# A change to a kernel

A Trainium2 kernel in raw Bass. Each change is traced through the code before it is run; then its result is given, and at the end why.

## The inputs

The reference program's inputs, by name, type and shape:

~~~text
x: float32 [2, 256, 128]
ctx_1024: float32 [2, 512, 128]
mask_BxSxS2_bk1: bool [2, 256, 512]
L0_attn_ln1_g: float32 [128]
L0_attn_ln1_b: float32 [128]
L0_attn_ln_g: float32 [128]
L0_attn_ln_b: float32 [128]
L0_attn_w1_w: float32 [128, 128]
L0_attn_w1_b: float32 [128]
L0_attn_v1_w: float32 [128, 128]
L0_attn_v1_b: float32 [128]
L0_attn_w2_w: float32 [128, 128]
L0_attn_w2_b: float32 [128]
L0_attn_conv_w: float32 [128, 1, 3]
L0_attn_dt_w: float32 [128, 128]
L0_attn_dt_b: float32 [128]
L0_attn_Bp_w: float32 [128, 16]
L0_attn_Bp_b: float32 [16]
L0_attn_Cp_w: float32 [128, 16]
L0_attn_Cp_b: float32 [16]
L0_attn_A_log: float32 [128, 16]
L0_attn_D_p: float32 [128]
L0_attn_ln2_g: float32 [128]
L0_attn_ln2_b: float32 [128]
L0_attn_ff1_w: float32 [128, 384]
L0_attn_ff1_b: float32 [384]
L0_attn_ff2_w: float32 [384, 128]
L0_attn_ff2_b: float32 [128]
L0_xattn_cos: float32 [512, 32]
L0_xattn_sin: float32 [512, 32]
L0_xattn_ln_lat_g: float32 [128]
L0_xattn_ln_lat_b: float32 [128]
L0_xattn_ln_ctx_g: float32 [128]
L0_xattn_ln_ctx_b: float32 [128]
L0_xattn_Wq: float32 [128, 1024]
L0_xattn_Wkv: float32 [128, 2048]
L0_xattn_Wo: float32 [1024, 128]
L0_xattn_bo: float32 [128]
L0_ffn_router_w: float32 [8, 128]
L0_ffn_expert_w1: float32 [8, 512, 128]
L0_ffn_expert_w2: float32 [8, 128, 512]
L1_attn_Wd_q_w: float32 [128, 64]
L1_attn_Wd_q_b: float32 [64]
L1_attn_Wu_q_w: float32 [64, 128]
L1_attn_Wu_q_b: float32 [128]
L1_attn_Wq_r_w: float32 [64, 128]
L1_attn_Wq_r_b: float32 [128]
L1_attn_Wk_r_w: float32 [128, 128]
L1_attn_Wk_r_b: float32 [128]
L1_attn_Wd_kv_w: float32 [128, 64]
L1_attn_Wd_kv_b: float32 [64]
L1_attn_Wu_k_w: float32 [64, 128]
L1_attn_Wu_k_b: float32 [128]
L1_attn_Wu_v_w: float32 [64, 128]
L1_attn_Wu_v_b: float32 [128]
L1_attn_Wo_w: float32 [128, 128]
L1_attn_Wo_b: float32 [128]
L1_xattn_Wq: float32 [128, 16, 8]
L1_xattn_bq: float32 [16, 8]
L1_xattn_Wk: float32 [128, 16, 8]
L1_xattn_bk: float32 [16, 8]
L1_xattn_Wv: float32 [128, 16, 8]
L1_xattn_bv: float32 [16, 8]
L1_xattn_Wo: float32 [16, 8, 128]
L1_xattn_bo: float32 [128]
L1_ffn_gate_w: float32 [32, 128]
L1_ffn_e_bias: float32 [32]
L1_ffn_up_w: float32 [32, 64, 128]
L1_ffn_down_w: float32 [32, 128, 64]
L1_ffn_shared_up_w: float32 [256, 128]
L1_ffn_shared_down_w: float32 [128, 256]
~~~

## The kernel

This version passes the check below. Parts that the changes do not touch are left out, as marked.

~~~python
from contextlib import ExitStack
import numpy as np
from concourse import mybir
P = 128
D = 128
B, T = 2, 256
N = B * T
NJ = N // P
CS = 512
NC_TILES = B * CS // P
STATE = 16
GD = P // STATE
NG = D // GD
H = 16
# ... lines 15 to 44 left out
def program(nc, a, out):
# ... lines 46 to 48 left out
    with ctx:
# ... lines 50 to 116 left out
        xT = sb("xT", [P, N])
# ... lines 118 to 215 left out
        S = {k: sem(k) for k in (
# ... lines 217 to 219 left out
            "spread_d", "spread_x", "dA_done", "dBx_done", "scan_done", "hC_done", "y_ps",
# ... lines 221 to 225 left out
            "dn0_acc", "stored",
            "cdown_ps", "cdown_done", "qk_ps", "qk_done", "va_ps", "va_done",
            "kx_ps", "kx_done", "vx_ps", "vx_done", "mask_done",
            "g1_ps", "g1_exp", "cmb_done", "cmbT_ps", "cms_done", "up1_ps", "relu_done", "cb_ps",
            "h1_done", "sq_done", "y1_ps", "ones",
            "scratch", "x_stack", "x_zero0", "x_zero1", "fours_pool", "fours_dve", "fours_act", "nm_ps", "ones_col", "sel_k", "a_k_parts",
            "x_k_parts")}
        for L in "ax":
            for k in ("q_parts", "spread_ps", "spread", "smax_ps",
                      "redmax", "mT_ps", "nm_done", "nm_stack0", "nm_stack1", "s_ps", "e_exp",
                      "e_used", "o_sb",
                      "oT_ps", "o_norm", "aT_ps", "aT_done", "y_ps"):
                S[f"{L}_{k}"] = sem(f"{L}_{k}")
        def tiles_of(name):
            return NC_TILES if name == "ctx" else NJ // B if name in HALVES else NJ
        def normed_tiles(name, j=None):
            tiles = [tiles_of(n) for n in NORMS[:NORMS.index(name) + 1]]
            return sum(tiles) if j is None else sum(tiles[:-1]) + j + 1
        def own(eng, chain):
            count = [0]
            def link(ins, beside=None):
                count[0] += 1
                at = count[0]
                ins.then_inc(chain, 1)
                if beside:
                    beside()
                eng.wait_ge(chain, at)
            return link
        ORDER = ([(0, 0), (0, 1), (1, 0), (1, 1), (2, 0), (3, 0), (2, 1), (3, 1)]
                 + [(q, i) for i in (2, 3) for q in range(4)])
        QUADS = ([(0, 0, 1), (0, 0, 2), (0, 1, 1), (0, 1, 2), (1, 0, 1), (0, 2, 1), (1, 1, 1), (1, 2, 1)]
                 + [(0, 2, 2)] + [(1, i, 2) for i in range(PARTS)]
                 + [(kind, i, q) for q in (3, 0) for kind in range(2) for i in range(PARTS)])
        QUAD_SEMS = {1: ("second_quads", 1), 2: ("late_quads", 1), 3: ("second_quads", 2), 0: ("late_quads", 2)}
# ... lines 260 to 266 stand in the diff
        def heads_of(L, k):
            b, i = divmod(k, H // GROUP[L])
            return b, GROUP[L] * i
        def row_steps(L):
            return 2 * GROUP[L] * KEYS[L] // 512
        def row_of(L, m):
            k, i = divmod(m, row_steps(L))
            b, h = heads_of(L, k)
            return b, i % 2, h + i // 2 * (512 // KEYS[L])
        def first_slots(L):
            slots = []
            for m in range(AHEAD[L]):
# ... lines 279 to 285 stand in the diff
            slots, m, last = [], AHEAD[L], groups(L)
            k = sum(kind == "max" for kind, _ in first_slots(L))
            for n in range(B * (H // 4) * KEYS[L] // P):
# ... lines 289 to 300 stand in the diff
            first = first_slots(L)
            cycle = FIRST_BANKS[L]
            banks = [cycle[i % len(cycle)] for i in range(len(first))]
            if L == "x":
                banks[-2:] = [6, 7]
            return ([(None, s, bank) for s, bank in zip(first, banks)]
                    + [(n, s, 6 + i % 2) for i, (n, s) in enumerate(later_slots(L))])
        def first_banks(L):
            return [(s, bank) for n, s, bank in placed_slots(L) if n is None]
        def slots_beside(L, n):
            return [(s, bank) for at, s, bank in placed_slots(L) if at == n]
        def before_in_bank(L, slot):
            placed = placed_slots(L)
            at = [s for _, s, _ in placed].index(slot)
            same = [s for n, s, bank in placed[:at] if bank == placed[at][2]]
            return same[-1] if same else None
        UP1 = (2, 3, 0, 1)
        FF_BANKS = (0, 3, 5)
        K_FIRST = 9
        def key_banks(n):
            return ((6, 7), (6, 7), (4, 3), (1, 2), (6, 7), (4, 3), (6, 7), (5, 2))[n] if n < 8 else (7, 6)
        NU = (SH + C1) // 2
        def hidden(b, u):
            return hsh[:, b, :] if u == 0 else hh[:, b, u - 1, :]
        UNITS = [(x, None) for x in range(E0 // 2)] + [(x, b) for b in range(B) for x in range(E0 // 2, E0)]
        NU0, WHOLE = len(UNITS), E0 // 2
        def tiles0(k):
            b = UNITS[k][1]
            return range(NJ) if b is None else range(2 * b, 2 * b + 2)
        def cols0(k):
            b = UNITS[k][1]
            return slice(0, N) if b is None else slice(b * T, (b + 1) * T)
        def ups0(k):
            return F0 * k if k <= WHOLE else F0 * WHOLE + F0 // 2 * (k - WHOLE)
        def up_bank0(k, c):
            return (F0 * k + c) % 3 if k < WHOLE else (1, 0)[c]
        def hidden0(k, c):
            return eh0[:, k % 2, c, :] if k < WHOLE else eh0_half[:, k % 2, c, :]
        def down_bank0(k):
            return 5 + k % 2 if k < WHOLE else (5, 2)[k % 2]
        def pair(bank, i):
            return ps[:, bank, i * T:(i + 1) * T]
        FRONT = ({"xT": pair(4, 0), "cdown": pair(4, 1), "kr": pair(6, 0), "ks": pair(6, 1),
                  "ku": pair(3, 0), "qr": pair(7, 0), "qs": pair(7, 1), "qu": pair(4, 0)},
                 {"xT": pair(5, 0), "cdown": pair(5, 1), "kr": pair(0, 0), "ks": pair(0, 1),
                  "ku": pair(7, 0), "qr": pair(6, 0), "qs": pair(6, 1), "qu": pair(5, 0)})
        def spread_bank(n):
            return (6, 3)[n % 2] if n < H // 2 else (3, 6)[n % 2]
        NM0 = {"a": 0, "x": groups("a")}
        def half(t, b):
            return t[:, b * NJ // B:(b + 1) * NJ // B, :].rearrange("p j d -> p (j d)")
# ... lines 352 to 359 stand in the diff
            at = k * T if CHAIN_BANKS[L][b] == (7, 7) else 0
            return ps[:, CHAIN_BANKS[L][b][k], at:at + T]
# ... lines 362 to 370 stand in the diff
            sp.wait_ge(S[f"x_zero{half}"], 2 - half)
            for c in range(PARTS * PARTS):
                sp.dma_start(ks["x"][DH * c:DH * c + DH, heads, :],
                             scr_kx[P // 2 * half:P // 2 * half + P // 2, c // PARTS, :]
                             .rearrange("(h d) t -> d h t", d=DH)).then_inc(S["x_stack"], 16)
            sp.dma_start(ks["x"][STACK:ROWS, heads, :], ones_rows[:, heads, :]
                         ).then_inc(S["x_stack"], 16)
        @block.sync
        def _(sp):
            sp.dma_start(x[:], a["x"]).then_inc(ld["x"], 16)
            sp.dma_start(rowv[:], a["rowv"].partition_broadcast(P)).then_inc(ld["rowv"], 16)
            sp.dma_start(vec[:], a["vec"]).then_inc(ld["vec"], 16)
            sp.dma_start(ident[:], a["ident"]).then_inc(ld["ident"], 16)
            sp.dma_start(w_mix[:], a["w_mix"]).then_inc(ld["mix"], 16)
            sp.dma_start(sel_g[:], a["sel_g"]).then_inc(ld["sel"], 16)
            sp.dma_start(sel_y[:], a["sel_y"]).then_inc(ld["sel"], 16)
            sp.dma_start(cx[:], a["cx"]).then_inc(ld["cx"], 16)
            sp.dma_start(w_ff[:], a["w_ff"]).then_inc(ld["ff"], 16)
            sp.dma_start(w_x1[:], a["w_x1"]).then_inc(ld["x1"], 16)
            sp.dma_start(rope0[:], a["rope0"]).then_inc(ld["rope0"], 16)
            sp.dma_start(w_x0[:], a["w_x0"]).then_inc(ld["x0"], 16)
            sp.dma_start(neg_i[:], a["neg_i"]).then_inc(ld["mask"], 16)
            sp.dma_start(w_r0[:], a["w_r0"]).then_inc(ld["e0"], 16)
            sp.dma_start(w_a1[:], a["w_a1"]).then_inc(ld["a1"], 16)
            sp.dma_start(w_u1[:], a["w_u1"]).then_inc(ld["a1"], 16)
            sp.dma_start(rope1[:], a["rope1"]).then_inc(ld["a1"], 16)
            sp.dma_start(w_g1[:], a["w_g1"]).then_inc(ld["e1"], 16)
            sp.dma_start(w_sh[:], a["w_sh"]).then_inc(ld["e1"], 16)
            sp.dma_start(eb[:], a["eb"].partition_broadcast(P)).then_inc(ld["e1"], 16)
            for kind, i, q in QUADS:
                name, turn = QUAD_SEMS[q]
                if turn == 2:
                    sp.wait_ge(S[name], 16 * 2 * PARTS)
# ... lines 404 to 448 left out
        def _(pool):
# ... lines 450 to 557 left out
            def minus_parts(L, k):
                m, done = k % 2, S[f"{L}_nm_done"]
                src, parts = nm[0:GROUP[L], m, :], nmp[0:GROUP[L], m, :, :]
# ... lines 561 to 563 left out
                nc.gpsimd.tensor_copy(parts[:, 0, :], src).then_inc(done, 1)
                pool.wait_ge(done, PARTS * k + 1)
                link(nc.gpsimd.tensor_tensor(src, src, parts[:, 0, :], ALU.subtract))
                nc.gpsimd.tensor_copy(parts[:, 1, :], src).then_inc(done, 1)
                pool.wait_ge(done, PARTS * k + 2)
                nc.gpsimd.tensor_tensor(parts[:, 2, :], src, parts[:, 1, :], ALU.subtract
# ... lines 570 to 611 left out
        def _(act):
            link = own(act, act_own)
            def to_cols(dst, bank, ready, done, scale=None, bias=None, n=1):
                act.wait_ge(S[ready], n)
# ... lines 616 to 627 left out
            to_cols(xT[:], 0, "xT_ps", "xT_done", v("ln_g"), v("ln_b"), 1)
# ... lines 629 to 659 left out
            def evac0(c, kind):
# ... lines 661 to 666 left out
                elif kind in ("v0", "v1"):
# ... lines 668 to 684 left out
            to_cols(xT[:], 0, "xT_ps", "xT_done", v("ln2_g"), v("ln2_b"), 2)
# ... lines 686 to 690 left out
            to_cols(xT[:], 0, "xT_ps", "xT_done", v("lat_g"), v("lat_b"), 3)
# ... lines 692 to 709 left out
            to_cols(xT[:], 0, "xT_ps", "xT_done", n=4)
# ... lines 711 to 721 left out
            def front_cols(b):
                act.wait_ge(S["xT_ps"], 5 + b)
                nc.scalar.activation(xT[:, b * T:(b + 1) * T], FRONT[b]["xT"], ACT.Copy
# ... lines 725 to 748 left out
                nc.scalar.activation(ex1[:, n % 3, :].rearrange("p (r n) -> p r n", r=2),
                                     ps[:, 2 * (n % 2):2 * (n % 2) + 2, :], ACT.Exp, scale=scale
                                     ).then_inc(S[f"{L}_e_exp"], 1)
            def attend_a():
                def spread(n):
                    kind, b, f = SPREADS[n]
                    act.wait_ge(S["a_spread_ps"], n + 1)
                    bank = spread_bank(n)
                    four = ps[:, bank:bank + 2, :].rearrange("p a (h t) -> p (a h) t", h=2)
                    if kind == "q":
                        ins = nc.scalar.activation(qs[:, b, 4 * f:4 * f + 4, :], four, ACT.Copy)
                    else:
                        ins = nc.scalar.activation(ks["a"][:, 4 * f:4 * f + 4, b * T:(b + 1) * T], four,
                                                   ACT.Identity, bias=ones_col[:])
                    ins.then_inc(S["a_spread"], 1)
                act.wait_ge(S["ones_col"], 1)
                gather_four(0)
                for n in range(6):
                    spread(n)
                front_cols(1)
                spread(6)
                spread(7)
                front_latent(1)
                minus_max("a", 0, dict(first_banks("a"))["max", 0])
                set_table(ACT.Exp)
                gather_four(1)
                for n in range(8, 16):
                    spread(n)
                minus_max("a", 1, dict(first_banks("a"))["max", 1])
                for n in range(B * (H // 4) * KEYS["a"] // P):
                    exp_late("a", n)
                    for (kind, i), bank in slots_beside("a", n - 1) if n else ():
                        if kind == "max":
# ... lines 782 to 788 stand in the diff
                act.wait_ge(S["x_spread_ps"], n + 1)
                nc.scalar.activation(qs[:, b, h:h + 2, :],
                                     ps[:, bank, :].rearrange("p (h t) -> p h t", h=2), ACT.Copy
                                     ).then_inc(S["x_spread"], 1)
            def minus_max(L, k, bank):
                act.wait_ge(S[f"{L}_mT_ps"], k + 1)
                if k >= 2:
                    act.wait_ge(S[f"{L}_nm_done"], PARTS * (k - 1))
                nc.scalar.activation(nm[0:GROUP[L], k % 2, :], ps[0:GROUP[L], bank, 0:T], ACT.Copy,
                                     scale=-1.0).then_inc(S["nm_ps"], 1)
            def attend_x():
                for n in spreads_x(-1):
                    spread_x(n, 4 + n % 2)
                for (kind, i), bank in slots_beside("x", None):
                    if kind == "max":
                        minus_max("x", i, bank)
                        continue
                    for n in spreads_x(i):
                        spread_x(n, 4 + n % 2)
                    if i == SECOND["xT"]:
                        half_cols("a", 1)
                for n in range(B * (H // 4) * KEYS["x"] // P):
                    exp_late("x", n)
# ... lines 812 to 817 stand in the diff
                        half_cols("x", 0)
                    if n == BESIDE["x"]["router"] + 1:
                        gate_exp(0)
            def attended_cols(L, b):
                act.wait_ge(S[f"{L}_aT_ps"], b + 1)
                nc.scalar.activation(aoT1[:, b * T:(b + 1) * T], chain(L, b, 0), ACT.Copy
                                     ).then_inc(S[f"{L}_aT_done"], 1)
            def half_cols(L, b):
                act.wait_ge(S["xT_ps"], 7 + 2 * "ax".index(L) + b)
                nc.scalar.activation(xT[:, b * T:(b + 1) * T], chain(L, b, 0), ACT.Copy
                                     ).then_inc(S["xT_done"], 1)
            def gate_exp(b):
                act.wait_ge(S["g1_ps"], b + 1)
                nc.scalar.activation(lg1[:, 0, 2 * b:2 * b + 2],
                                     chain("x", b, 1)[:, 0:2 * E1].rearrange("p (j e) -> p j e", j=2),
                                     ACT.Exp, scale=-1.0).then_inc(S["g1_exp"], 1)
            def relu(b, u):
                i = NU * b + u
                act.wait_ge(S["up1_ps"], i + 1)
                nc.scalar.activation(rl[:, i % 4, :], ps[:, UP1[i % 4], :], ACT.Relu
                                     ).then_inc(S["relu_done"], 1)
            def square(b, u):
                i = NU * b + u
                act.wait_ge(S["relu_done"], i + 1)
                nc.scalar.activation(hidden(b, u), rl[:, i % 4, :], ACT.Square
                                     ).then_inc(S["sq_done"], 1)
            attend_a()
            attend_x()
            for u in range(NU):
                relu(0, u)
                if u == 0:
                    attended_cols("x", 1)
                if u == XT_AFTER:
                    half_cols("x", 1)
# ... lines 852 to 860 left out
        def _(dve):
# ... lines 862 to 886 left out
            def split(src, parts, rest, done, before=0, op=None, by=None):
                if op is None:
                    nc.vector.tensor_copy(parts[0], src).then_inc(done, 1)
                    dve.wait_ge(done, before + 1)
                    link(nc.vector.tensor_tensor(rest, src, parts[0], ALU.subtract))
                else:
                    nc.vector.tensor_scalar(parts[0], src, by, None, op).then_inc(done, 1)
                    dve.wait_ge(done, before + 1)
                    link(nc.vector.scalar_tensor_tensor(rest, src, by, parts[0], op, ALU.subtract))
                nc.vector.tensor_copy(parts[1], rest).then_inc(done, 1)
                dve.wait_ge(done, before + 2)
                nc.vector.tensor_tensor(parts[2], rest, parts[1], ALU.subtract).then_inc(done, 1)
# ... lines 899 to 960 left out
            for s in range(NG):
                dve.wait_ge(S["spread_x"], s + 1)
# ... lines 963 to 993 left out
            def add_and_norm(bank, ready, n, res, name, meanwhile=None):
                dve.wait_ge(S[ready], n)
# ... lines 996 to 1131 left out
            def row_max(L, m, bank):
                b, q, h = row_of(L, m)
                heads = 512 // KEYS[L]
# ... lines 1135 to 1157 left out
            def kept(L, n):
                nk = KEYS[L] // P
                if n % nk == nk - 1:
                    i = n // nk
                    b, g = divmod(i, H // 4)
                    dve.wait_ge(S[f"{L}_e_used"], n + 1)
                    nc.vector.tensor_copy(og[:, g, b * T:(b + 1) * T], ps[:, 4 + i % 2, 0:T]
                                          ).then_inc(S[f"{L}_o_sb"], 1)
            def a_summed(b):
                dve.wait_ge(S["a_y_ps"], b + 1)
                dve.wait_ge(S["res_ready"], 4)
                link(nc.vector.tensor_tensor(half(summed, b), chain("a", b, 1),
                                             half(resid, b), ALU.add))
                statistics(f"post3_{b}", summed[:, 2 * b:2 * b + 2, :])
            def a_scaled(b):
                scaled(f"post3_{b}", summed[:, 2 * b:2 * b + 2, :], x[:, 2 * b:2 * b + 2, :])
            def attend_a():
                for (kind, i), bank in slots_beside("a", None):
                    if kind != "row":
                        continue
                    row_max("a", i, bank)
                    if i == 1:
                        front_scaled(1)
                    if i == 7:
                        rotated(1, "k")
                        rotated(1, "q")
                        gather_four("qa", 1, 0)
                dve.wait_ge(S["va_ps"], 1)
                dve.wait_ge(S["ones"], 2)
                nc.vector.tensor_tensor(
                    values_of("a"), ps[:, 0, :].rearrange("p (j h d) -> p j h d", j=NJ, h=H),
                    rv4("Wu_v_b").rearrange("p j (h d) -> p j h d", h=H), ALU.add
                ).then_inc(S["va_done"], 1)
                for n in range(B * (H // 4) * KEYS["a"] // P):
                    for (kind, i), bank in slots_beside("a", n):
                        if kind == "row":
# ... lines 1194 to 1204 stand in the diff
                dve.wait_ge(S["qk_ps"], 13 + b)
                split(chain("a", b, 1), [parts1["qx"][:, i, cols] for i in range(3)],
                      cv[:, 0, cols], S["x_q_parts"], PARTS * b, ALU.add, v("bq"))
                gather_four("qx", b, 0)
            def attend_x(factor):
                for (kind, i), bank in slots_beside("x", None):
                    if kind == "row":
                        row_max("x", i, bank)
                        if i == SECOND["xT"]:
                            a_scaled(1)
                        if i == SECOND["parts"]:
                            query_parts(1)
                for n in range(B * (H // 4) * KEYS["x"] // P):
                    for (kind, i), bank in slots_beside("x", n):
                        if kind == "row":
                            row_max("x", i, bank)
                    kept("x", n)
                    if n == TURNED["x"]:
                        normed_rows("x", 0, factor)
                    if n == BESIDE["x"]["y"]:
                        x_summed(0)
                        x_scaled(0)
                    router = n - BESIDE["x"]["router"] - 2
                    if router == 0:
                        scored(0)
                    if router == 1:
                        grouped(0)
                    if router == 2:
                        picked(0)
                    if router == 3:
                        weighed(0)
                normed_rows("x", 1, factor)
            def x_summed(b):
# ... lines 1238 to 1292 left out
            def weighed(b):
                J = slice(2 * b, 2 * b + 2)
                link(nc.vector.scalar_tensor_tensor(lg1[:, 0, J], sel1[:, 1, J, 0:E1], 0.5 * FAR,
                                                    lg1[:, 2, J], ALU.is_ge, ALU.mult))
                link(nc.vector.tensor_reduce(den0[:, 0, J], lg1[:, 0, J], AX.X, ALU.add))
                link(nc.vector.tensor_scalar(den0[:, 0, J], den0[:, 0, J], 1e-20, None, ALU.add))
                link(nc.vector.reciprocal(den0[:, 1, J], den0[:, 0, J]))
                nc.vector.scalar_tensor_tensor(
                    cmb[:, J], lg1[:, 0, J], 2.5,
                    den0[:, 1, J].rearrange("p (j o) -> p j o", o=1).broadcast_to([P, 2, E1]),
                    ALU.mult, ALU.mult).then_inc(S["cmb_done"], 1)
            def spread_weights(b):
                cols, bank = slice(b * T, (b + 1) * T), (5, 7)[b]
                dve.wait_ge(S["cmbT_ps"], b + 1)
                got = ps[0:E1, bank, 0:T]
                link(nc.vector.tensor_copy(cmp_[:, 0, cols], got))
                link(nc.vector.tensor_tensor(cmf[:, 1, cols], got, cmp_[:, 0, cols], ALU.subtract))
                link(nc.vector.tensor_copy(cmp_[:, 1, cols], cmf[:, 1, cols]))
                link(nc.vector.tensor_tensor(cmp_[:, 2, cols], cmf[:, 1, cols], cmp_[:, 1, cols],
                                             ALU.subtract))
                for i in range(PARTS):
                    ins = nc.vector.tensor_copy(cms[E1 * i:E1 * (i + 1), cols], cmp_[:, i, cols])
                ins.then_inc(S["cms_done"], 1)
            def gated(b, u):
                i, k = NU * b + u, (NU - 1) * b + u - 1
                dve.wait_ge(S["cb_ps"], k + 1)
                dve.wait_ge(S["sq_done"], i + 1)
                nc.vector.tensor_tensor(hidden(b, u), ps[:, 6 - k % 2, :], hidden(b, u), ALU.mult
                                        ).then_inc(S["h1_done"], 1)
            def y_summed(b):
                dve.wait_ge(S["y1_ps"], b + 1)
                link(nc.vector.tensor_tensor(half(summed, b), ps[:, ACC[b], 0:T], half(x, b), ALU.add))
                statistics(f"post5_{b}", summed[:, 2 * b:2 * b + 2, :])
# ... lines 1326 to 1332 stand in the diff
            x_summed(1)
            gated(0, 1)
            x_scaled(1)
            for u in (2, 3):
                gated(0, u)
            scored(1)
            grouped(1, (4, 5, 6))
            picked(1, (7, 8))
            weighed(1)
            spread_weights(1)
            for u in (1, 2):
                gated(1, u)
            y_summed(0)
            for u in (3, 4):
                gated(1, u)
            y_scaled(0)
            for u in range(5, NU):
                gated(1, u)
            y_summed(1)
            y_scaled(1)
        @block.tensor
        def _(pe):
            def mm(o, lhsT, rhs, start=True, stop=True, shared=False):
                return nc.tensor.matmul(o, lhsT, rhs, start=start, stop=stop, skip_group_check=shared)
            def idle_work(bank, n):
                for _ in range(n):
                    mm(ps[:, bank, 0:P], ident[:], ident[:])
            def to_cols(bank, src, done, norm=None):
                for j in range(NJ):
                    if norm:
                        pe.wait_ge(norm_out, normed_tiles(norm, j))
                    ins = nc.tensor.transpose(ps[:, bank, j * P:(j + 1) * P], src[:, j, :], ident[:])
                ins.then_inc(S[done], 1)
# ... lines 1366 to 1376 left out
            mm(ps[:, 1, :], w_mix[:, 0, :], xT[:]).then_inc(S["w1_ps"], 1)
            mm(ps[:, 2, :], w_mix[:, 1, :], xT[:]).then_inc(S["v1_ps"], 1)
# ... lines 1379 to 1411 left out
            def first_spread(kind, s):
# ... lines 1413 to 1416 left out
                ins.then_inc(S[("spread_d", "spread_x")[kind]], 1)
# ... lines 1418 to 1425 left out
            for s, (q, i) in enumerate(ORDER):
# ... lines 1427 to 1434 left out
                mm(ps[:, 2 + s % 2, :], sel_g[:, i, :], quads[:, 1, q, :]
                   ).then_inc(S["spread_x"], 1)
# ... lines 1437 to 1453 left out
            for c in range(FF):
                if c == 1:
                    pe.wait_ge(S["k0_mul"], 6)
                mm(ps[:, FF_BANKS[c], :], w_ff[:, c, :], xT[:]).then_inc(S["ff_ps"], 1)
# ... lines 1458 to 1505 left out
            mm(ps[:, 3, :], w_x0[:, 0, 3, :], xT[:]).then_inc(S["q0_ps"], 1)
# ... lines 1507 to 1513 left out
            for n in range(4 * NPAIR):
                c, u = divmod(n, 4)
                later = K_FIRST + c
                if c + 1 < NPAIR and u == 0:
                    pe.wait_ge(S["k0_mul"], 2 * later)
                    mm(ps[:, 6, :], w_x0[:, c + 1, 3, :], xT[:]).then_inc(S["q0_ps"], 1)
                elif c + 1 < NPAIR and u == 1:
                    keys0(later, (0,))
                elif c + 1 < NPAIR and u == 2:
                    pe.wait_ge(S["q0_done"], c + 2)
                    keys0(later, (1,))
                elif c + 1 == NPAIR:
# ... lines 1526 to 1557 left out
            for j in range(NJ):
                ins = mm(ps[:, 4, j * E0:(j + 1) * E0], xT[:, j * P:(j + 1) * P], w_r0[:])
            ins.then_inc(S["r0_ps"], 1)
            def up0(k, cs=()):
                expert = UNITS[k][0]
                for c in cs if cs else range(F0 if k < WHOLE else F0 // 2):
# ... lines 1564 to 1567 left out
                    if k < WHOLE:
                        ins = mm(ps[:, bank, :], w_up0[:, expert, c * P:(c + 1) * P], xT[:])
                    else:
                        for i in range(2):
                            ins = mm(pair(bank, i), w_up0[:, expert, (2 * c + i) * P:(2 * c + i + 1) * P],
                                     xT[:, cols0(k)])
# ... lines 1574 to 1587 left out
            def front_cols(b):
                for q in range(2):
                    pe.wait_ge(norm_out, normed_tiles(f"post2_{b}", q))
                    ins = nc.tensor.transpose(FRONT[b]["xT"][:, q * P:(q + 1) * P],
                                              x[:, 2 * b + q, :], ident[:])
                ins.then_inc(S["xT_ps"], 1)
            def front_products(b):
                pe.wait_ge(ld["a1"], 48)
                pe.wait_ge(S["xT_done"], 5 + b)
                rhs = xT[:, b * T:(b + 1) * T]
# ... lines 1598 to 1615 left out
            def spread_a(n):
# ... lines 1617 to 1620 left out
                        pe.wait_ge(S[f"fours_{who}"], PARTS * at if who == "pool" else at)
                if n == 0:
                    pe.wait_ge(S["sel_k"], PARTS)
                    pe.wait_ge(S["qk_done"], 2)
                if n == H // 2:
                    pe.wait_ge(S["a_spread"], n)
                elif n >= 2:
                    pe.wait_ge(S["a_spread"], n - 1)
                if n == H // 2 + 1:
                    pe.wait_ge(S["qk_done"], 4)
                for r in range(4):
                    dst = pair(spread_bank(n) + r // 2, r % 2)
                    if kind == "q":
                        ins = mm(dst, sel_s[:, r, :], fours[:, f, b * T:(b + 1) * T])
                    else:
                        ins = mm(dst, sel_k[:, r, :], fours_k[:, f, b * T:(b + 1) * T])
                ins.then_inc(S["a_spread_ps"], 1)
            up0(0)
            for k in range(NU0 - 3):
                up0(k + 1)
                down0(k)
            front_cols(0)
            up0(NU0 - 2, (0,))
            front_products(0)
            up0(NU0 - 2, (1,))
            latent_products(0)
            down0(NU0 - 3)
            up0(NU0 - 1)
            down0(NU0 - 2)
            pe.wait_ge(ld["sel_s"], 32)
            spread_a(0)
            down0(NU0 - 1)
            def used(L, slot):
# ... lines 1654 to 1659 stand in the diff
                b, q, h0 = row_of(L, m)
                j = 2 * b + q
                if L == "a":
                    pe.wait_ge(S["a_spread"], max(SPREADS.index((kind, b, h0 // 4)) for kind in "kq") + 1)
                else:
                    pe.wait_ge(S["x_spread"], H // 2 * b + h0 // 2 + 1)
                for h in range(512 // KEYS[L]):
                    ins = mm(ps[:, bank, h * KEYS[L]:(h + 1) * KEYS[L]],
                             qs[:, b, h0 + h, q * P:(q + 1) * P],
                             ks[L][:, h0 + h, b * KEYS[L]:(b + 1) * KEYS[L]])
                ins.then_inc(S[f"{L}_smax_ps"], 1)
            def max_cols(L, k, bank):
                b, h0 = heads_of(L, k)
                pe.wait_ge(S[f"{L}_redmax"], (k + 1) * row_steps(L))
                for q in range(2):
                    ins = nc.tensor.transpose(ps[0:GROUP[L], bank, q * P:(q + 1) * P],
                                              mx[L][:, 2 * b + q, h0:h0 + GROUP[L]], ident[:])
                ins.then_inc(S[f"{L}_mT_ps"], 1)
            def spread_x(n, bank):
                b, u = divmod(n, H // 2)
                f, i = divmod(u, 2)
                if f:
                    pe.wait_ge(S["fours_pool"], PARTS * (GATHERED["pool"].index(("qx", b, f)) + 1))
                else:
                    pe.wait_ge(S["fours_dve"], GATHERED["dve"].index(("qx", b, 0)) + 1)
                for r in range(2):
                    ins = mm(ps[:, bank, r * T:(r + 1) * T], sel_s[:, 2 * i + r, :],
                             fours[:, f, b * T:(b + 1) * T])
                ins.then_inc(S["x_spread_ps"], 1)
            def fill_slot(L, slot, bank, idle=0):
                kind, i = slot
                before = before_in_bank(L, slot)
                if before:
                    used(L, before)
# ... lines 1694 to 1699 stand in the diff
                nk = KEYS[L] // P
                b, g, k = n // (4 * nk), n // nk % 4, n % nk
                if n >= 2:
                    pe.wait_ge(S[f"{L}_e_exp"], n - 1)
                group = (16 * b + 4 * g) // GROUP[L]
                if k == 0 and 4 * g % GROUP[L] == 0:
                    pe.wait_ge(S[f"{L}_nm_stack{group % 2}"], 16 * PARTS * (group // 2 + 1))
                for r in halves:
                    bank = 2 * (n % 2) + r
                    for i in range(2):
                        h = 4 * g + 2 * r + i
                        ins = mm(ps[:, bank, i * T:(i + 1) * T],
                                 ks[L][:, h, b * KEYS[L] + k * P:b * KEYS[L] + (k + 1) * P],
                                 qs[:, b, h, :], L == "a" or i == 0, L == "a", L == "x")
                    if L == "x":
                        for i in range(2):
                            ins = mm(ps[:, bank, i * T:(i + 1) * T], neg_i[:], mk[:, b, k, :],
                                     False, i == 1, True)
                if 1 in halves:
                    ins.then_inc(S[f"{L}_s_ps"], 1)
            def values(L, n):
                nk = KEYS[L] // P
                b, g, k = n // (4 * nk), n // nk % 4, n % nk
                i = n // nk
                pe.wait_ge(S[f"{L}_e_exp"], n + 1)
                if k == 0 and i >= 2:
                    pe.wait_ge(S[f"{L}_o_sb"], i - 1)
                for r in range(4):
                    ins = mm(ps[32 * r:32 * r + 32, 4 + i % 2, 0:T],
                             v1[L][:, b * nk + k, 2 * DH * (4 * g + r):2 * DH * (4 * g + r) + 32],
                             ex1[:, n % 3, r * T:(r + 1) * T],
                             k == 0, k == nk - 1)
                ins.then_inc(S[f"{L}_e_used"], 1)
            def out_rows(L, b, gs):
                if b == 0:
                    used(L, ("max", groups(L) - 1))
                elif L == "x":
# ... lines 1737 to 1759 left out
            def half_cols(L, b):
                name = f"post{3 + 'ax'.index(L)}_{b}"
                for q in range(2):
                    pe.wait_ge(norm_out, normed_tiles(name, q))
                    ins = nc.tensor.transpose(chain(L, b, 0)[:, q * P:(q + 1) * P],
                                              x[:, 2 * b + q, :], ident[:])
                ins.then_inc(S["xT_ps"], 1)
            def queries(b):
                pe.wait_ge(S["xT_done"], 7 + b)
                mm(chain("a", b, 1), w_x1[:, 0, :], xT[:, b * T:(b + 1) * T]
                   ).then_inc(S["qk_ps"], 1)
            def attend_a():
                total = B * (H // 4) * KEYS["a"] // P
# ... lines 1773 to 1775 left out
                for slot, bank in slots_beside("a", None):
                    if slot == ("row", 8):
                        idle_work(2, 8)
                        for n in (8, 9, 10, 11):
                            spread_a(n)
                    fill_slot("a", slot, bank, 1 if slot in (("row", 0), ("row", 1), ("row", 8)) else 0)
                    if slot == ("row", 1):
                        spread_a(5)
                    if slot == ("row", 3):
                        front_cols(1)
                        spread_a(6)
                    if slot == ("row", 5):
                        spread_a(7)
                    if slot == ("row", 6):
                        front_products(1)
                    if slot == ("max", 0):
                        latent_products(1)
                    if slot in (("row", 9), ("row", 11), ("row", 13)):
                        spread_a(12 + (slot[1] - 9) // 2)
                spread_a(15)
                values_a()
                for slot, bank in slots_beside("a", None)[-2:]:
                    used("a", slot)
                pe.wait_ge(S["va_done"], 1)
                pe.wait_ge(S["a_spread"], len(SPREADS))
                logits("a", 0)
                for n in range(total):
                    if n + 1 < total:
                        logits("a", n + 1)
                    for slot, bank in slots_beside("a", n):
                        fill_slot("a", slot, bank)
                    if n == TURNED["a"]:
                        out_rows("a", 0, range(H // 4))
                    if n == BESIDE["a"]["aT"]:
# ... lines 1810 to 1823 stand in the diff
                pe.wait_ge(S["a_o_sb"], 2 * (H // 4))
                for n in spreads_x(-1):
                    spread_x(n, 4 + n % 2)
                pe.wait_ge(S["mask_done"], 2)
                pe.wait_ge(S["vx_done"], 2)
                pe.wait_ge(S["x_stack"], 2 * 16 * (PARTS * PARTS + 1))
                for slot, bank in slots_beside("x", None):
                    fill_slot("x", slot, bank, 1)
                    if slot[0] == "row":
                        for n in spreads_x(slot[1]):
                            pe.wait_ge(S["x_spread"], n - 1)
                            spread_x(n, 4 + n % 2)
                        if slot[1] == SECOND["xT"]:
                            half_cols("a", 1)
# ... lines 1838 to 1844 stand in the diff
                    for slot, bank in beside[:1]:
                        fill_slot("x", slot, bank)
                    if n + 1 < total:
                        logits("x", n + 1, (0,))
                    for slot, bank in beside[1:2]:
                        fill_slot("x", slot, bank)
                    if n + 1 < total:
                        logits("x", n + 1, (1,))
                    for slot, bank in beside[2:]:
                        fill_slot("x", slot, bank)
                    if n == TURNED["x"]:
                        out_rows("x", 0, range(H // 4))
                    if n == total - 2:
                        pe.wait_ge(S["xT_done"], 9)
                        pe.wait_ge(S["g1_exp"], 1)
                        out_rows("x", 1, range(H // 4 - 1))
                    if n == BESIDE["x"]["aT"]:
                        attended_cols("x", 0)
                    if n == BESIDE["x"]["y"]:
                        attended_rows("x", 0)
                    if n == BESIDE["x"]["xT"]:
                        half_cols("x", 0)
                    if n == BESIDE["x"]["router"]:
                        router(0)
                    values("x", n)
                out_rows("x", 1, (H // 4 - 1,))
                up1(0, 0)
                up1(0, 1)
                weights_cols(0)
                attended_cols("x", 1)
                up1(0, 2)
                attended_rows("x", 1)
            def router(b):
                pe.wait_ge(ld["e1"], 80)
                pe.wait_ge(S["xT_done"], 9 + b)
                for q in range(2):
                    j = 2 * b + q
                    ins = mm(chain("x", b, 1)[:, q * E1:(q + 1) * E1], xT[:, j * P:(j + 1) * P], w_g1[:])
                ins.then_inc(S["g1_ps"], 1)
            def up1(b, u):
# ... lines 1885 to 1887 left out
                for k in range(2):
                    m = 2 * u + k
                    w = w_sh[:, m, :] if m < SH else w_up1[:, m - SH, :]
                    ins = mm(ps[:, UP1[i % 4], k * T:(k + 1) * T], w, xT[:, b * T:(b + 1) * T])
# ... lines 1892 to 1932 left out
            half_cols("x", 1)
# ... lines 1934 to 1936 left out
            router(1)
# ... lines 1938 to 2055 left out
~~~

## The check

Each version is built for the chip and then run in the instruction-level simulator with its race detector on. The run must end, and the outputs must be finite and agree with the reference within bounds. A version can fail by a data race, a semaphore race, a deadlock, NaN or inf, wrong values, a read of memory that it has not written, or a refusal by the build. The simulator fills memory that was never written with NaN and refuses most reads of bytes that still belong to an earlier tile.

## Change 1, to the kernel above

~~~diff
--- before.py
+++ after.py
@@ -260,7 +260,7 @@
         SUMMED = ((0, 2, 4, 5), (1, 3, 6, 7), (8, 9, 10, 11), (12, 13, 14, 15))
         KEYS = {"a": T, "x": CS}
         GROUP = {"a": 8, "x": 4}
-        AHEAD = {"a": 16, "x": 18}
+        AHEAD = {"a": 16, "x": 14}
         FIRST_BANKS = {"a": (1, 2), "x": (6, 7, 2, 3)}
         def groups(L):
             return B * H // GROUP[L]
@@ -279,7 +279,7 @@
                 slots.append(("row", m))
                 if L == "a" and (m + 1) % row_steps(L) == 0:
                     slots.append(("max", m // row_steps(L)))
-                if L == "x" and m % row_steps(L) == 1 and m > 1:
+                if L == "x" and m % row_steps(L) == 0 and m:
                     slots.append(("max", m // row_steps(L) - 1))
             return slots
         def later_slots(L):
@@ -289,12 +289,14 @@
                 ready = k < last and (k + 1) * row_steps(L) <= m
                 if L == "a" and ready:
                     slots.append((n, ("max", k)))
-                rate = 3 if not ready and (L == "x" or n < 2) else 2
+                rate = 3 if not ready and (n >= H // 2 if L == "x" else n < 2) else 2
                 for i in range(m, min(m + rate, last * row_steps(L))):
                     slots.append((n, ("row", i)))
                 m += rate
                 if L == "x" and ready:
                     slots.append((n, ("max", k)))
+                if L == "x" and n < H // 2:
+                    slots.append((n, ("spread", H // 2 + n)))
                 k += ready
             return slots
         def placed_slots(L):
@@ -352,8 +354,8 @@
         ACC = (4, 3)
         def first_in(L, banks):
             return [s for n, s, bank in placed_slots(L) if n is None and bank in banks][-1]
-        TURNED = {"a": 9, "x": 19}
-        BESIDE = {"a": {"aT": 11, "y": 12}, "x": {"aT": 20, "y": 21, "xT": 24, "router": 25}}
+        TURNED = {"a": 8, "x": 19}
+        BESIDE = {"a": {"aT": 10, "y": 11, "xT": 14}, "x": {"aT": 20, "y": 21, "xT": 24, "router": 25}}
         TURNED_BANKS = {"a": ((6, 7), (0, 1)), "x": ((6, 7), (6, 7))}
         CHAIN_BANKS = {"a": ((6, 7), (0, 1)), "x": ((6, 7), (7, 7))}
         def chain(L, b, k):
@@ -362,9 +364,9 @@
         def spreads_x(m):
             if m < 0:
                 return [0, 1]
-            return [m - 2] if 8 <= m < AHEAD["x"] else [2 + m // 2] if m % 2 else []
+            return [2 + m // 2] if m % 2 and m < H - 4 else []
         XT_AFTER, ROUTER_AFTER = 6, 7
-        SECOND = {"xT": 1, "q": 3, "parts": 5}
+        SECOND = {"xT": 1, "q": 4, "parts": 8}
         block = ctx.enter_context(nc.Block())
         def stack_x(sp, half):
             heads = slice(HB * half, HB * half + HB)
@@ -782,7 +784,8 @@
                             minus_max("a", i, bank)
                     if n == BESIDE["a"]["aT"] + 1:
                         attended_cols("a", 0)
-                half_cols("a", 0)
+                    if n == BESIDE["a"]["xT"]:
+                        half_cols("a", 0)
                 attended_cols("a", 1)
             def spread_x(n, bank):
                 b, h = divmod(2 * n, H)
@@ -812,6 +815,9 @@
                     for (kind, i), bank in slots_beside("x", n - 1) if n else ():
                         if kind == "max":
                             minus_max("x", i, bank)
+                    for (kind, i), bank in slots_beside("x", n):
+                        if kind == "spread":
+                            spread_x(i, bank)
                     if n == BESIDE["x"]["aT"] + 1:
                         attended_cols("x", 0)
                     if n == BESIDE["x"]["xT"] + 1:
@@ -1194,11 +1200,12 @@
                             row_max("a", i, bank)
                     if n == BESIDE["a"]["y"] + 1:
                         a_summed(0)
-                    if n == B * (H // 4) * KEYS["a"] // P - 1:
+                    if n == BESIDE["a"]["y"] + 2:
                         a_scaled(0)
                     kept("a", n)
                     if n == TURNED["a"]:
                         normed_rows("a", 0, 1.0)
+                query_parts(0)
                 normed_rows("a", 1, 1.0)
             def query_parts(b):
                 cols = slice(b * T, (b + 1) * T)
@@ -1326,7 +1333,6 @@
             def y_scaled(b):
                 scaled(f"post5_{b}", summed[:, 2 * b:2 * b + 2, :], normed[:, 2 * b:2 * b + 2, :])
             attend_a()
-            query_parts(0)
             a_summed(1)
             attend_x(1.0 / float(np.sqrt(np.float32(DH))))
             spread_weights(0)
@@ -1654,6 +1660,8 @@
                 kind, i = slot
                 if kind == "row":
                     pe.wait_ge(S[f"{L}_redmax"], i + 1)
+                elif kind == "spread":
+                    pe.wait_ge(S["x_spread"], i + 1)
                 else:
                     pe.wait_ge(S["nm_ps"], NM0[L] + i + 1)
             def rows(L, m, bank):
@@ -1694,6 +1702,8 @@
                 if kind == "row":
                     idle_work(bank, idle)
                     rows(L, i, bank)
+                elif kind == "spread":
+                    spread_x(i, bank)
                 else:
                     max_cols(L, i, bank)
             def logits(L, n, halves=(0, 1)):
@@ -1810,14 +1820,16 @@
                         attended_cols("a", 0)
                     if n == total - 1:
                         out_rows("a", 1, range(H // 4 - 1))
+                    if n == BESIDE["a"]["xT"]:
+                        half_cols("a", 0)
+                    if n == BESIDE["a"]["xT"] + 1:
+                        queries(0)
                     values("a", n)
                     if n == BESIDE["a"]["y"]:
                         attended_rows("a", 0)
             def attend_x():
                 total = B * (H // 4) * KEYS["x"] // P
-                half_cols("a", 0)
                 out_rows("a", 1, (H // 4 - 1,))
-                queries(0)
                 attended_cols("a", 1)
                 attended_rows("a", 1)
                 idle_work(2, 8)
@@ -1838,7 +1850,7 @@
                         if slot[1] == SECOND["q"]:
                             queries(1)
                 logits("x", 0)
-                pe.wait_ge(S["x_spread"], H)
+                pe.wait_ge(S["x_spread"], H // 2)
                 used("x", first_in("x", (2, 3)))
                 for n in range(total):
                     beside = slots_beside("x", n)
~~~

### Trace

1. The diff, hunk by hunk.
- `AHEAD["x"]` goes from 18 to 14: fewer x rows before the logits loop.
- `first_slots`: x maxima follow rows with `m % 8 == 0`.
- `later_slots`: x rate becomes 2 for n < 8; `("spread", 8 + n)` slots are added there, banks 6/7.
- `TURNED["a"]` 9 to 8; a's aT/y 10/11, new xT 14. x's entries stay: TURNED 19, aT 20, y 21, xT 24, router 25.
- `spreads_x`: only spreads 0..7 ahead, banks 4/5. `SECOND` becomes xT 1, q 4, parts 8.
- ACT: `half_cols("a", 0)` moves into the a loop; x loop gains `spread_x(i, bank)`.
- DVE: `a_scaled(0)` one trip after `a_summed(0)`; `query_parts(0)` before `normed_rows("a", 1, 1.0)`.
- PE: `used` and `fill_slot` learn "spread"; `half_cols("a", 0)` and `queries(0)` move into the a loop.
- PE: the x loop's entry wait falls from 16 to 8 on `x_spread`.

2. First x slots by hand. `row_steps("x")` = 2*4*512/512 = 8 and `groups("x")` = 8. Slots are row 0..8, max 0, row 9..13: 15 slots. Banks cycle 6,7,2,3, and the last two are forced, so row 12 is in 6 and row 13 in 7. Row 12 follows row 11 in bank 6, with `redmax` 12 waited; row 13 follows max 0 in bank 7, with `nm_ps` 5 waited. `first_in("x", (2, 3))` is row 10 in bank 3, whose wait (`redmax` 11) also covers row 9 in bank 2. Banks 2 and 3 are free for logits 1.

3. Spreads ahead. Odd m below 12 give spreads 2..7, after 0 and 1. Row m needs `x_spread` >= m//4 + 1, so row 13 needs 4. Bank 4+n%2 is reused under `pe.wait_ge(S["x_spread"], n - 1)`. At loop entry 8 spreads are awaited, which frees banks 4 and 5 for `values`. Closed.

4. Could `query_parts(1)`, now after row 8, still be reading bank 1 (`chain("a", 1, 1)`) when logits 0 of x writes banks 0 and 1? DVE runs it before `row_max` 9, and `split` waits on both ops that read the bank (`dve.wait_ge(done, before + 1)`, then `link`). PE passed row 12 only after `redmax` 12, so those reads are over.

5. The a loop, total 16. The later a slots put max 2 at n = 3 and max 3 at n = 7. `out_rows("a", 0, ...)` at n = 8 calls `used("a", ("max", 3))`, that is `nm_ps` >= 4. ACT gives it in trip 8 after exp 8, whose logits PE issued at n = 7. `kept(7)` supplies the fourth `a_o_sb` count. That closes.

6. The rest of the a chain: ACT copies aT in trip 11; PE `attended_rows` at n = 11; DVE sums in trip 12 and scales in trip 13; PE `half_cols` at n = 14 waits on that norm; ACT copies in trip 14; PE `queries(0)` at n = 15 waits `xT_done` 7. Each producer is earlier on its own queue than anything that waits on the consumer. Bank 7 then holds q until `query_parts(0)`; x row 1 in bank 7 stands behind `spread_x(0)`, which waits `fours_dve` of ("qx", 0, 0), gathered after that split. No overlap there.

7. Later x slots, starting with m = 14 and k = 1:
- n=0: rows 14, 15, spread 8; m=16.
- n=1: ready (16 <= 16): rows 16, 17, max 1, spread 9; m=18, k=2.
- n=2,3,4: two rows and a spread each; m=24.
- n=5: rows 24, 25, max 2, spread 13; m=26, k=3.
- n=6,7: m=30, spreads 14, 15.
- n=8: rate 3, rows 30..32; m=33.
- n=9: max 3, m=35. n=10, 11: m=41.
- n=12: max 4, m=43. n=13, 14: m=49.
- n=15: max 5, m=51. n=16, 17: m=57.
- n=18: ready (56 <= 57): rows 57, 58, max 6; m=59, k=7.
- n=19: 64 <= 59 is false; rows 59, 60, 61; m=62.
- n=20: rows 62, 63; m=65.
- n=21: 64 <= 65: max 7.

8. Is a spread's bank protected? Spread 8 takes bank 6 after row 14 (`redmax` 15). Row 17 takes bank 6 next and waits `x_spread` 9. ACT performs that spread in trip 0 after exp 0, needing nothing later from PE. In trip 1, ACT does spread 9 before max 1 in trip 2; PE's row 18 (bank 7, after max 1) needs ACT's exp 2, whose logits PE issued at n = 1. No cycle. Row 32, the first of b = 1, needs `x_spread` 9 at n = 8, well after spread 8.

9. Do the maxima arrive before their logits? Group G's logits are issued at n = 4G-1: 3, 7, 11, 15, 19, 23, 27. Maxima 1..7 stand at 1, 5, 9, 12, 15, 18, 21. All are ahead.

10. `TURNED["x"]` stayed 19 while the last maximum moved. What does the turn wait on? At n = 19 PE runs `out_rows("x", 0, range(H // 4))`, whose first act for b == 0 is `used(L, ("max", groups(L) - 1))`, here ("max", 7). `used` gives `pe.wait_ge(S["nm_ps"], NM0[L] + i + 1)` = 4 + 7 + 1 = 12.

11. Who brings `nm_ps` to 12? `minus_max` adds one per maximum: four for a, then x's 0..7. The twelfth is x's max 7. ACT's `minus_max("x", 7, ...)` waits `x_mT_ps` 8, incremented by the eighth `max_cols("x", ...)`, which PE issues in `fill_slot` at n = 21. PE is at n = 19, on a wait in its own queue, in front of that instruction. With max 6 placed at n = 18, `nm_ps` can reach only 11.

12. Is that count consistent with the code before? There m = 18 and k = 2 at n = 0, x rate 3 when not ready: max 2 at n = 2, then 5, 8, 11, 14, and max 7 at 17. The turn at 19 came after it. With 14 rows ahead and rate 2 for eight trips, max 7 slips four trips, past the turn. No other engine can break it: `max_cols` exists only in PE's stream.

13. Weighing. The slot banks, the moved a chain and the lowered entry wait are closed by printed waits. One fault remains, certain on every schedule: PE at x trip 19 waits for `nm_ps` 12, which needs its own transpose of trip 21. ACT, Pool and DVE would then starve behind it. The forecast is a deadlock, with no earlier race or wrong read found.

Verdict before the run: it deadlocks (chance of passing: 3 in 100).

### Result

The version deadlocked.

~~~text
DeadlockException: Deadlock detected!
simulate(): machine quiescent with 14 timeline(s) still parked — deadlock:
  Core 0: ACT waits for PE, PE waits for ACT.
  Core 0: ACT is stuck at I-1408 (EventSemaphore, just before kernel.py:751): x_s_ps (Sem246) is 21 and must be >= 22. PE I-4972 (Matmult, kernel.py:1362) would add 1, but comes 24 instructions after I-4940, where PE is stuck; 10 more instructions would add to it.
  Core 0: PE is stuck at I-4940 (EventSemaphore, just before kernel.py:1752): nm_ps (Sem214) is 11 and must be >= 12. ACT I-1417 (Activation, kernel.py:800) would add
~~~

## Trying a fix

Steps 10 to 12 found this: PE's I-4940 is the turn's wait, `nm_ps` 11 against 12. ACT's I-1408 wants `x_s_ps` 22, the logits of trip 21. The message is cut after I-1417. The repair must turn no earlier than trip 21, with `weighed(0)` still inside trip 31.

~~~diff
--- before.py
+++ after.py
@@ -355,6 +355,6 @@
         def first_in(L, banks):
             return [s for n, s, bank in placed_slots(L) if n is None and bank in banks][-1]
-        TURNED = {"a": 8, "x": 19}
-        BESIDE = {"a": {"aT": 10, "y": 11, "xT": 14}, "x": {"aT": 20, "y": 21, "xT": 24, "router": 25}}
+        TURNED = {"a": 8, "x": 21}
+        BESIDE = {"a": {"aT": 10, "y": 11, "xT": 14}, "x": {"aT": 22, "y": 23, "xT": 25, "router": 26}}
         TURNED_BANKS = {"a": ((6, 7), (0, 1)), "x": ((6, 7), (6, 7))}
         CHAIN_BANKS = {"a": ((6, 7), (0, 1)), "x": ((6, 7), (7, 7))}
~~~

PE issues max 7 and logits 22 before the turn in trip 21, so ACT can finish exp 22 and bring `nm_ps` to 12. The chain follows at 22, 23, 25 and 26. `router` 26 puts `weighed(0)` in DVE's trip 31, the last one; 27 would drop it. The norm for `xT` comes from DVE's trip 23, behind `kept(23)`, whose values PE has issued. The left-out bodies of `out_rows` and the router steps are the remaining risk. Chance of passing: 88 in 100.

The patched version passed the check.

The run confirms that a turn at 21 ends the deadlock and that the moved x stages pass together; no run tested them apart, and the patched version was not run on a chip. The patch cures the order and keeps the whole change; x's first `out_rows` comes two trips later. "must turn no earlier than trip 21" is too strong: that holds only while max 7 stays at 21, and x's `rate` in `later_slots` is another place to mend.

## Why change 1 failed

A wait in one engine's queue may ask only for counts that do not depend on an instruction further down the same queue. The rule comes from program order on PE. Before the change the gap between the last maximum's trip and `TURNED["x"]` kept it, though no line ties the two. A chip would hang as well: the Trainium skill's page on debugging hangs lists unsatisfiable semaphore waits as a cause.

The trace in hindsight. The forecast was right. Steps 10 and 11 decided it, and the message prints the count that step 11 gave as the limit. Step 7's schedule recounts to the same trips, and so does step 12's earlier one. Steps 5 and 6 lean partly on left-out lines, among them the rest of `out_rows` and the bodies of `gather_four`. The stop settles the turn's wait; the patched version shares the moved a chain, the 14 rows ahead and the spread slots, and passes with them.

To carry over. When a change alters a generated slot schedule, recompute the trip of each slot that a wait at a hard-coded trip needs, the last slot included, and compare the two on the queue that issues both.
